# Reordering the last trip and tail of the `prepare` phase across engines, and starting the first two `weff` loads there

A Trainium2 kernel in raw Bass, reviewed for correctness before it was run.

## The reference

~~~python
import numpy as np
import jax
import jax.numpy as jnp
def _softmax(x, axis=-1):
    return jax.nn.softmax(x, axis=axis)
def _gelu(x):
    return jax.nn.gelu(x, approximate=True)
def _silu(x):
    return jax.nn.silu(x)
def _sigmoid(x):
    return jax.nn.sigmoid(x)
def _layernorm(x, axis=-1, eps=1e-05):
    m = jnp.mean(x, axis=axis, keepdims=True)
    v = jnp.var(x, axis=axis, keepdims=True)
    return (x - m) / jnp.sqrt(v + eps)
def _scatter_add(tgt, idx, src, axis=0):
    return tgt.at[idx].add(src)
def _segment_sum(src, seg, n):
    return jax.ops.segment_sum(src, seg, n)
kernel_name = 'mk_seq_preln_d1_jaxref_r8_e99c20'
def setup_inputs(seed: int=0):
    np.random.seed(seed)
    _w = jnp.asarray
    def _L0_attn_setup():
        import jax, jax.numpy as jnp
        import numpy as np
        B, S, H = (1, 256, 512)
        NH = 32
        Q_LORA, KV_LORA = (192, 64)
        QK_NOPE, QK_ROPE = (128, 64)
        Q_HEAD = QK_NOPE + QK_ROPE
        V_HEAD = 128
        key = jax.random.key(seed)
        ks = jax.random.split(key, 12)
        def lin(k, out_d, in_d):
            s = 1.0 / np.sqrt(in_d)
            return jax.random.uniform(k, (out_d, in_d), jnp.float32, -s, s)
        return {'hidden_size': jax.random.normal(ks[0], (B, S, H), jnp.float32), 'Wq_c': lin(ks[1], Q_LORA, H), 'bq_c': jnp.zeros((Q_LORA,), jnp.float32), 'Wq_up': lin(ks[2], NH * Q_HEAD, Q_LORA), 'bq_up': jnp.zeros((NH * Q_HEAD,), jnp.float32), 'Wkv_c': lin(ks[3], KV_LORA + QK_ROPE, H), 'bkv_c': jnp.zeros((KV_LORA + QK_ROPE,), jnp.float32), 'Wkv_up': lin(ks[4], NH * (QK_NOPE + V_HEAD), KV_LORA), 'bkv_up': jnp.zeros((NH * (QK_NOPE + V_HEAD),), jnp.float32), 'Wo': lin(ks[5], H, V_HEAD), 'bo': jnp.zeros((H,), jnp.float32)}
    _L0_attn_in = _L0_attn_setup()
    def _L0_ffn_setup():
        import jax, jax.numpy as jnp
        import numpy as np
        import math
        D = 512
        TOKENS = (4, 256)
        P = 0.8
        def conn_dense(kernel, x):
            w = jnp.where(kernel, jnp.asarray(1.0, x.dtype), jnp.asarray(-1.0, x.dtype))
            return x @ w
        def ei_dense(x, kernel, scale, p):
            in_dim = x.shape[-1]
            ne = round(in_dim * p)
            x_exc = x[..., :ne]
            x_inh = x[..., ne:]
            xx = jnp.concatenate([x_exc, -p / (1.0 - p) * x_inh], axis=-1)
            return scale * conn_dense(kernel, xx)
        key = jax.random.key(seed)
        ks = jax.random.split(key, 4)
        x = jax.random.normal(ks[0], (*TOKENS, D), dtype=jnp.float32)
        k0 = jax.random.bernoulli(ks[1], 0.5, (D, D))
        k1 = jax.random.bernoulli(ks[2], 0.5, (D, D))
        k2 = jax.random.bernoulli(ks[3], 0.5, (D, D))
        s = jnp.asarray(1.0 / math.sqrt(D), dtype=jnp.float32)
        return {'x': x, 'k0': k0, 's0': s, 'k1': k1, 's1': s, 'k2': k2, 's2': s}
    _L0_ffn_in = _L0_ffn_setup()
    _d = {'L0_attn_hidden_size': _L0_attn_in['hidden_size'], 'L0_attn_Wq_c': _L0_attn_in['Wq_c'], 'L0_attn_bq_c': _L0_attn_in['bq_c'], 'L0_attn_Wq_up': _L0_attn_in['Wq_up'], 'L0_attn_bq_up': _L0_attn_in['bq_up'], 'L0_attn_Wkv_c': _L0_attn_in['Wkv_c'], 'L0_attn_bkv_c': _L0_attn_in['bkv_c'], 'L0_attn_Wkv_up': _L0_attn_in['Wkv_up'], 'L0_attn_bkv_up': _L0_attn_in['bkv_up'], 'L0_attn_Wo': _L0_attn_in['Wo'], 'L0_attn_bo': _L0_attn_in['bo'], 'L0_ffn_k0': _L0_ffn_in['k0'], 'L0_ffn_s0': _L0_ffn_in['s0'], 'L0_ffn_k1': _L0_ffn_in['k1'], 'L0_ffn_s1': _L0_ffn_in['s1'], 'L0_ffn_k2': _L0_ffn_in['k2'], 'L0_ffn_s2': _L0_ffn_in['s2']}
    _x0 = _d['L0_attn_hidden_size']
    _d['L0_attn_hidden_size'] = jax.random.normal(jax.random.fold_in(jax.random.key(seed), 1), (2, 1024, 512), dtype=_x0.dtype)
    del _x0
    return _d
def reference(L0_attn_hidden_size, L0_attn_Wq_c, L0_attn_bq_c, L0_attn_Wq_up, L0_attn_bq_up, L0_attn_Wkv_c, L0_attn_bkv_c, L0_attn_Wkv_up, L0_attn_bkv_up, L0_attn_Wo, L0_attn_bo, L0_ffn_k0, L0_ffn_s0, L0_ffn_k1, L0_ffn_s1, L0_ffn_k2, L0_ffn_s2):
    def _L0_attn_ref(hidden_size, Wq_c, bq_c, Wq_up, bq_up, Wkv_c, bkv_c, Wkv_up, bkv_up, Wo, bo):
        import jax, jax.numpy as jnp
        import numpy as np
        B, S, H = (1, 256, 512)
        NH = 32
        Q_LORA, KV_LORA = (192, 64)
        QK_NOPE, QK_ROPE = (128, 64)
        Q_HEAD = QK_NOPE + QK_ROPE
        V_HEAD = 128
        b, s, _ = hidden_size.shape
        q_c = hidden_size @ Wq_c.T + bq_c
        q = (q_c @ Wq_up.T + bq_up).reshape(b, s, NH, Q_HEAD).transpose(0, 2, 1, 3)
        kv = hidden_size @ Wkv_c.T + bkv_c
        kv_nope, kv_rope = (kv[..., :KV_LORA], kv[..., KV_LORA:])
        kvu = (kv_nope @ Wkv_up.T + bkv_up).reshape(b, s, NH, QK_NOPE + V_HEAD).transpose(0, 2, 1, 3)
        k_nope, v = (kvu[..., :QK_NOPE], kvu[..., QK_NOPE:])
        k_rope = jnp.broadcast_to(kv_rope[:, None, :, :], (b, NH, s, QK_ROPE))
        k = jnp.concatenate([k_nope, k_rope], axis=-1)
        scores = jnp.einsum('bhqd,bhkd->bhqk', q, k) / np.sqrt(Q_HEAD)
        attn = jax.nn.softmax(scores, axis=-1)
        o = jnp.einsum('bhqk,bhkv->bhqv', attn, v)
        out = jnp.einsum('bhsv,Hv->bsH', o, Wo) + bo
        return out
    def _L0_ffn_ref(x, k0, s0, k1, s1, k2, s2):
        import jax, jax.numpy as jnp
        import numpy as np
        import math
        D = 512
        TOKENS = (4, 256)
        P = 0.8
        def conn_dense(kernel, x):
            w = jnp.where(kernel, jnp.asarray(1.0, x.dtype), jnp.asarray(-1.0, x.dtype))
            return x @ w
        def ei_dense(x, kernel, scale, p):
            in_dim = x.shape[-1]
            ne = round(in_dim * p)
            x_exc = x[..., :ne]
            x_inh = x[..., ne:]
            xx = jnp.concatenate([x_exc, -p / (1.0 - p) * x_inh], axis=-1)
            return scale * conn_dense(kernel, xx)
        h = s0 * conn_dense(k0, x)
        h = jax.nn.relu(h) * 2.0
        h = ei_dense(h, k1, s1, P)
        h = jax.nn.relu(h) * 2.0
        return ei_dense(h, k2, s2, P)
    x = L0_attn_hidden_size
    x = x + _L0_attn_ref(_layernorm(x, axis=-1), L0_attn_Wq_c, L0_attn_bq_c, L0_attn_Wq_up, L0_attn_bq_up, L0_attn_Wkv_c, L0_attn_bkv_c, L0_attn_Wkv_up, L0_attn_bkv_up, L0_attn_Wo, L0_attn_bo)
    x = x + _L0_ffn_ref(_layernorm(x, axis=-1), L0_ffn_k0, L0_ffn_s0, L0_ffn_k1, L0_ffn_s1, L0_ffn_k2, L0_ffn_s2)
    return x
_drawn_inputs = setup_inputs
def setup_inputs(seed=0):
    import zlib
    import numpy as np
    out = dict(_drawn_inputs(seed))
    spreads = {'L0_attn_bq_c': (0.0, 0.8),
     'L0_attn_bq_up': (0.0, 0.8),
     'L0_attn_bkv_c': (0.0, 0.1),
     'L0_attn_bkv_up': (0.0, 0.1),
     'L0_attn_bo': (0.0, 0.1)}
    factors = {'L0_attn_Wq_c': 3.935, 'L0_attn_Wq_up': 3.698}
    for name, (base, spread) in spreads.items():
        noise = np.random.default_rng([zlib.crc32(name.encode()), seed]).standard_normal(out[name].shape)
        drawn = base * np.exp(spread * noise) if base else spread * noise
        out[name] = jnp.asarray(drawn.astype(out[name].dtype))
    for name, factor in factors.items():
        out[name] = (out[name] * factor).astype(out[name].dtype)
    return out
~~~

## The kernel before

This version passed the check below.

Parts that the change does not touch are left out, as marked.

~~~python
from contextlib import ExitStack
import numpy as np
import concourse.bass as bass
from concourse import mybir
F32 = mybir.dt.float32
F32R = mybir.dt.float32r
U8 = mybir.dt.uint8
ACT = mybir.ActivationFunctionType
ALU = mybir.AluOpType
AX = mybir.AxisListType
ds = bass.ds
P = 128
NH = 32
NOPE, ROPE, VH = 128, 64, 128
QHEAD = NOPE + ROPE
QL, KVL = 192, 64
QB = QL - P
HID = 512
KT = HID // P
BATCH, SEQ = 2, 1024
TOK = BATCH * SEQ
TT = TOK // P
BLK = 512
NB = TOK // BLK
UN = BLK // P
KEYT = SEQ // P
NG = NB * NH
EPS = 1e-5
SCALE = float(1.0 / np.sqrt(QHEAD))
EXC = round(HID * 0.8)
INH = float(np.float32(-0.8 / (1.0 - 0.8)))
R_WK = QL
R_BK = R_WK + KVL
R_BQ = R_BK + 1
R_QR = R_BQ + 1
R_N = R_QR + 2 * ROPE
HG = 4
def f32(ap):
    return ap.bitcast(F32)
def prepare(nc, dram, keep):
    with ExitStack() as ctx:
        sb = lambda n, s, d=F32: ctx.enter_context(nc.sbuf_tensor(n, s, d))
        ps = lambda n: ctx.enter_context(nc.psum_tensor(n, [P, 512], F32))
        sem = lambda n: ctx.enter_context(nc.semaphore(n))
# ... lines 45 to 76 left out
        W = 66
# ... lines 78 to 80 left out
        block = ctx.enter_context(nc.Block())
        def turns(eng, head, turn):
            head(0)
            with eng.Fori(0, NB - 1) as n:
# ... lines 85 to 87 left out
        def _(pool):
            for free in (emptied, proj_out, latent_low, n_out, split_done, xn_used, xnL_ready, xnL_ready, *split_out):
                pool.sem_inc(free, 1)
            nc.gpsimd.memset(ident[:], 0.0).then_inc(const, 1)
            nc.gpsimd.memset(ones[:], 1.0).then_inc(const, 1)
            nc.gpsimd.memset(eps[:], EPS).then_inc(const, 1)
            nc.gpsimd.memset(scales[:], SCALE).then_inc(const, 1)
            pool.wait_ge(const, 4)
            nc.gpsimd.affine_select(out=ident[:], in_=ident[:], compare_op=ALU.not_equal, fill=1.0, base=0,
                                    pattern=[[-1, P]], channel_multiplier=1).then_inc(const, 1)
            pool.wait_ge(wlH_ready, 1)
            nc.gpsimd.tensor_tensor(wlL[:], wl[:], f32(wlH[:]), ALU.subtract).then_inc(wlL_ready, 1)
            def scale_rope(n, i):
                pool.wait_ge(raw_in[i], 16 * n + 16)
                pool.wait_ge(split_done, 2 * n + i + 1)
                nc.gpsimd.tensor_tensor(full[:, :, :, KVL:P], raw[i][:, :, R_QR:R_N].rearrange("p h (s c) -> p h s c", s=2),
                                        scales[:], ALU.mult).then_inc(rope_done, 1)
            with pool.Fori(0, NB) as n:
                scale_rope(n, 0)
                tok = ds(n * BLK, BLK)
                for j, (src, rows, part) in enumerate(((kvf, P, "kvT"), (qaf, P, "qa"), (qbf, QB, "qb"))):
                    pool.wait_ge(proj_out, 3 * n + j + 2)
                    nc.gpsimd.tensor_tensor(keep[part + "L"][0:rows, tok], src[0:rows, :], f32(keep[part + "H"][0:rows, tok]),
                                            ALU.subtract).then_inc(latent_low, 1)
                scale_rope(n, 1)
        @block.sync
        def _(sp):
            def load(g, i):
                sp.dma_start(raw[i][:], dram["raw"][g].rearrange("p (h c) -> p h c", h=HG)).then_inc(raw_in[i], 16)
            def load_x(n):
                if n:
                    sp.wait_ge(x_in, 16 * n)
                sp.dma_start(x_all[:, UN * n:UN * (n + 1), :],
                             dram["x"][n * BLK:(n + 1) * BLK, :].rearrange("(t p) d -> p t d", p=P)).then_inc(x_in, 16)
            def store(g, i):
                sp.dma_start(dram["weff"][g].rearrange("h p c -> p h c"),
                             f32(split[i][:].rearrange("p h t c -> p h (t c)"))).then_inc(split_out[i], 16)
            load_x(0)
# ... lines 126 to 131 left out
            load_x(2)
            load_x(3)
            with sp.Fori(0, groups // 2 - 1) as g2:
                for i in range(2):
                    sp.wait_ge(split_done, 2 * g2 + i + 2)
                    store(2 * g2 + i, i)
                    load(2 * g2 + i + 2, i)
            for i in range(2):
                sp.wait_ge(split_done, groups + i)
                store(groups - 2 + i, i)
            for i in range(2):
                sp.wait_ge(split_out[i], 16 * (groups // 2) + 1)
        @block.tensor
        def _(pe):
            mm = nc.tensor.matmul
            def turned(n, tiles):
                for t in tiles:
                    pe.wait_ge(xnL_ready, UN * n + t + 1)
                    pe.wait_ge(xn_ready, UN * n + t + 1)
                    for k in range(KT):
                        last = nc.tensor.transpose(psT[t % 2][:, k * P:(k + 1) * P], xn[:, t, k * P:(k + 1) * P], ident[:])
                    last.then_inc(xn_used, 1)
            def project(n):
                pe.wait_ge(xnL_ready, UN * n + UN + 2)
                pe.wait_ge(proj_out, 3 * n + 1)
                for j, out in enumerate((psA, psB, psC)):
                    c = slice(j * P, (j + 1) * P)
# ... lines 159 to 162 left out
                    last.then_inc(proj_done, 1)
            def absorb(n, i):
                pe.wait_ge(raw_in[i], 16 * n + 16)
                pe.wait_ge(emptied, 2 * n + i + 1)
                for h in range(HG):
                    right = raw[i][:, h, R_WK:R_WK + W]
                    mm(vA[:, h, :], raw[i][:, h, 0:P], right, start=True, stop=True)
                    last = mm(vB[:, h, :], raw[i][:, h, P:R_BK], right, start=True, stop=True)
                last.then_inc(absorbed, 1)
            def head(n):
                pe.wait_ge(const, 5)
                turned(n, range(UN))
                pe.wait_ge(wlL_ready, 1)
            def turn(n, nxt):
                project(n)
                if nxt is not None:
                    turned(nxt, (0, 1))
                absorb(n, 0)
                if nxt is not None:
                    turned(nxt, (2, 3))
                pe.wait_ge(n_out, n + 1)
                pe.wait_ge(proj_out, 3 * n + 2)
                absorb(n, 1)
                for u in range(UN):
                    last = nc.tensor.transpose(psN[:, u * KVL:(u + 1) * KVL], kvf[0:KVL, u * P:(u + 1) * P],
                                               ident[0:KVL, 0:KVL])
                last.then_inc(n_done, 1)
            turns(pe, head, turn)
            pe.wait_ge(wc_ready, 1)
            mm(psA[0:NH, 0:1], bqk[:], ones[:], start=True, stop=True).then_inc(bsum_done, 1)
            pe.wait_ge(latent_low, 3 * NB + 1)
            banks = (psB, psC, psT[0], psT[1])
            for n in range(NB):
                tok, out = slice(n * BLK, (n + 1) * BLK), banks[n][0:NH, :]
                mm(out, wcAH[:], keep["qaH"][:, tok], start=True, stop=False)
                mm(out, wcAH[:], keep["qaL"][:, tok], start=False, stop=False)
                mm(out, wcAL[:], keep["qaH"][:, tok], start=False, stop=False)
                mm(out, wcBHL[:], keep["qbH"][:, tok], start=False, stop=False)
                mm(out, wcBHL[0:QB, :], keep["qbL"][0:QB, tok], start=False, stop=True).then_inc(cT_done, 1)
            for n in range(NB):
                pe.wait_ge(cT_out, n + 1)
                for t in range(UN * n, UN * (n + 1)):
                    last = nc.tensor.transpose(psE[:, t * NH:(t + 1) * NH], cT[:, t * P:(t + 1) * P], ident[0:NH, 0:NH])
            last.then_inc(c_done, 1)
        @block.scalar
        def _(act):
            def deviation(n):
                act.wait_ge(stats, 2 * UN * n + 2 * UN)
                nc.scalar.activation(std[:], mv[:, :, 1], ACT.Sqrt, bias=eps[:]).then_inc(std_done, 1)
            def read_turned(n, tiles):
                for t in tiles:
                    act.wait_ge(xn_used, UN * n + t + 2)
                    nc.scalar.activation(xnH[:, :, t * P:(t + 1) * P], psT[t % 2][:].rearrange("p (k c) -> p k c", k=KT),
                                         ACT.Copy).then_inc(xnH_ready, 1)
            def read_absorbed(n, i):
                g = 2 * n + i
                act.wait_ge(absorbed, g + 1)
                act.wait_ge(split_done, g + 1)
                heads = ds(g * HG, HG)
                nc.scalar.activation(full[:, :, 0, 0:KVL], vA[:, :, 0:KVL], ACT.Copy, scale=SCALE)
                nc.scalar.activation(full[0:QB, :, 1, 0:KVL], vB[0:QB, :, 0:KVL], ACT.Copy, scale=SCALE)
                nc.scalar.activation(wcA[:, heads], vA[:, :, KVL], ACT.Copy, scale=SCALE)
                nc.scalar.activation(wcB[0:QB, heads], vB[0:QB, :, KVL], ACT.Copy, scale=SCALE)
                nc.scalar.activation(keep["beff"][0:KVL, heads], vB[QB:P, :, KVL + 1], ACT.Copy,
                                     scale=SCALE).then_inc(emptied, 1)
            def head(n):
                act.wait_ge(w_in, 32)
                nc.scalar.activation(wlH[:], wl[:], ACT.Copy).then_inc(wlH_ready, 1)
                act.wait_ge(const, 4)
                deviation(n)
                read_turned(n, range(UN))
            def turn(n, nxt):
                if nxt is not None:
                    deviation(nxt)
                tok = ds(n * BLK, BLK)
                act.wait_ge(n_out, n + 1)
                act.wait_ge(latent_low, 3 * n + 1)
                for j, (out, src, hi) in enumerate(((kvf, psA, "kvTH"), (qaf, psB, "qaH"), (qbf, psC, "qbH"))):
                    act.wait_ge(proj_done, 3 * n + j + 1)
                    nc.scalar.activation(out[:], src[:], ACT.Identity, bias=pb[:, j:j + 1])
                    nc.scalar.activation(keep[hi][:, tok], src[:], ACT.Identity, bias=pb[:, j:j + 1]).then_inc(proj_out, 1)
                if nxt is not None:
                    read_turned(nxt, (0, 1))
                read_absorbed(n, 0)
                if nxt is not None:
                    read_turned(nxt, (2, 3))
                read_absorbed(n, 1)
            turns(act, head, turn)
            act.wait_ge(bsum_done, 1)
            nc.scalar.activation(bsum[0:NH, :], psA[0:NH, 0:1], ACT.Copy).then_inc(bsum_out, 1)
            act.wait_ge(bsum_out, 1)
            for n, out in enumerate((psB, psC, psT[0], psT[1])):
                act.wait_ge(cT_done, n + 1)
                nc.scalar.activation(cT[:, n * BLK:(n + 1) * BLK], out[0:NH, :], ACT.Identity,
                                     bias=bsum[0:NH, :]).then_inc(cT_out, 1)
        @block.vector
        def _(dve):
            v = nc.vector
            def norm(n):
                rows = lambda t: x_all[:, ds(UN * n + t, 1), :].rearrange("p o d -> p (o d)")
                dve.wait_ge(x_in, 16 * n + 16)
                v.memset(spare[:], 0.0)
                for t in range(UN):
                    v.bn_stats(st[:, t, :], rows(t)).then_inc(stats, 1)
# ... lines 267 to 274 left out
                for t in range(UN):
                    v.tensor_scalar(xn[:, t, :], rows(t), mv[:, t, 0:1], rstd[:, t:t + 1],
                                    ALU.subtract, ALU.mult).then_inc(xn_ready, 1)
            def low_turned(n, tiles):
                for t in tiles:
                    dve.wait_ge(xnH_ready, UN * n + t + 1)
                    at = (slice(None), slice(None), slice(t * P, (t + 1) * P))
                    v.tensor_tensor(xnL[at], psT[t % 2][:].rearrange("p (k c) -> p k c", k=KT), f32(xnH[at]),
                                    ALU.subtract).then_inc(xnL_ready, 1)
            def split_absorbed(n, i):
                g = 2 * n + i
# ... lines 286 to 289 left out
                dve.wait_ge(rope_done, g + 1)
                dve.wait_ge(emptied, g + 2)
                dve.wait_ge(split_out[i], 16 * n + 1)
                high, low = split[i][:, :, 0, :], split[i][:, :, 1, :]
                v.tensor_copy(high, full[:, :, 0, :]).then_inc(half_done, 1)
                v.tensor_copy(split[i][0:QB, :, 2, :], full[0:QB, :, 1, :]).then_inc(half_done, 1)
                dve.wait_ge(half_done, 2 * g + 1)
                v.tensor_tensor(low, full[:, :, 0, :], f32(high), ALU.subtract)
                dve.wait_ge(half_done, 2 * g + 2)
                v.tensor_tensor(split[i][QB:P, :, 2, :], full[0:QB, :, 1, :], f32(split[i][0:QB, :, 2, :]),
                                ALU.subtract).then_inc(split_done, 1)
            def head(n):
                norm(n)
                low_turned(n, range(UN))
            def turn(n, nxt):
                if nxt is not None:
                    norm(nxt)
                if nxt is not None:
                    low_turned(nxt, (0, 1))
                split_absorbed(n, 0)
                if nxt is not None:
                    low_turned(nxt, (2, 3))
                split_absorbed(n, 1)
                dve.wait_ge(n_done, n + 1)
                four = psN[:, 0:UN * KVL].rearrange("p (u c) -> p u c", u=UN)
                kvn = keep["kvn"][:, ds(UN * n, UN), :]
                v.tensor_copy(kvn[:, :, 0:KVL], four).then_inc(n_high, 1)
                dve.wait_ge(n_high, n + 1)
                v.tensor_tensor(kvn[:, :, KVL:P], four, f32(kvn[:, :, 0:KVL]), ALU.subtract).then_inc(n_out, 1)
            turns(dve, head, turn)
            dve.wait_ge(emptied, groups + 1)
            v.tensor_copy(wcAH[:], wcA[:]).then_inc(wc_high, 1)
            v.tensor_copy(wcBHL[0:QB, :], wcB[0:QB, :]).then_inc(wc_high, 1)
            dve.wait_ge(wc_high, 2)
            v.tensor_tensor(wcAL[:], wcA[:], f32(wcAH[:]), ALU.subtract)
            v.tensor_tensor(wcBHL[QB:P, :], wcB[0:QB, :], f32(wcBHL[0:QB, :]), ALU.subtract).then_inc(wc_ready, 1)
            dve.wait_ge(bias_in, 16)
            v.tensor_scalar(keep["beff"][KVL:P, :], bqr[KVL:P, :], SCALE, None, ALU.mult)
            dve.wait_ge(c_done, 1)
            v.tensor_copy(keep["c_all"][:].rearrange("p (n h u) -> p n u h", n=NB, h=NH),
                          psE[:].rearrange("p (n u h) -> p n u h", n=NB, h=NH))
def event(g, k):
    if isinstance(g, int):
        if g == -1:
            return 1
        if g == NG or (g == NG - 1 and k > 6):
            return 9 * g + k - 3
    return 9 * g + k - 2
def bank(g, k, par):
    return event(g, k) % 2 if isinstance(g, int) else (par + k) % 2
def attention(nc, dram, keep):
    with ExitStack() as ctx:
        sb = lambda n, s, d=F32: ctx.enter_context(nc.sbuf_tensor(n, s, d))
        sem = lambda n: ctx.enter_context(nc.semaphore(n))
        weff = [sb(f"weff{i}", [P, 3, P], F32R) for i in range(2)]
        wv = [sb(f"wv{i}", [P, VH]) for i in range(2)]
        wvH = [sb(f"wvH{i}", [P, VH], F32R) for i in range(2)]
        wvHL = [sb(f"wvHL{i}", [P, VH], F32R) for i in range(2)]
        qeH = [sb(f"qeH{i}", [P, BLK], F32R) for i in range(2)]
        qeL = [sb(f"qeL{i}", [P, BLK], F32R) for i in range(2)]
        prob = [sb(f"prob{i}", [P, SEQ]) for i in range(UN)]
        PTH = [sb(f"PTH{i}", [P, KEYT, BLK], F32R) for i in range(2)]
        PTL = [sb(f"PTL{i}", [P, KEYT, BLK], F32R) for i in range(2)]
        onorm, onormH, onormLH = sb("onorm", [P, BLK]), sb("onormH", [P, BLK], F32R), sb("onormLH", [P, BLK], F32R)
        recip_row = [sb(f"recip_row{i}", [P, BLK]) for i in range(2)]
        mx, shift, rs, recip = (sb(n, [P, 2 * UN]) for n in ("mx", "shift", "rs", "recip"))
        bv, ones = sb("bv", [NH, VH]), sb("ones_row", [NH, BLK])
        unit = sb("unit_tile", [P, VH])
        S = ctx.enter_context(nc.psum_tensor("S", [P, 2, SEQ], F32))
        X = ctx.enter_context(nc.psum_tensor("X", [P, 2, BLK], F32))
        O = ctx.enter_context(nc.psum_tensor("O", [P, BLK], F32))
        V = ctx.enter_context(nc.psum_tensor("V", [P, BLK], F32))
        weff_in = [sem(f"weff_in{i}") for i in range(2)]
        wv_in = [sem(f"wv_in{i}") for i in range(2)]
        row_in = [sem(f"row_in{i}") for i in range(2)]
        names = ("bv_in", "ones_set", "scores_ready", "max_ready", "shift_ready", "probs_ready", "x_filled",
                 "high_out", "low_out", "recip_ready", "recip_out", "pv_done", "onorm_ready", "wv_done", "vsum_out",
                 "wv_split", "onorm_high", "onorm_low", "ffn_in", "row_ready")
        (bv_in, ones_set, scores_ready, max_ready, shift_ready, probs_ready, x_filled, high_out, low_out,
         recip_ready, recip_out, pv_done, onorm_ready, wv_done, vsum_out,
         wv_split, onorm_high, onorm_low, ffn_in, row_ready) = (sem(n) for n in names)
        ident = keep["ident"]
        block = ctx.enter_context(nc.Block())
        def steps(eng, body, after=2):
            for b in range(NB):
# ... lines 375 to 378 left out
                        body(b * NH + 2 * pair + par, b, 2 * pair + par, par)
                for h in (NH - 2, NH - 1):
                    body(b * NH + h, b, h, h % 2)
            for g in range(NG, NG + after):
                body(g, NB, g - NG, g % 2)
        def exists(g):
            return not isinstance(g, int) or 0 <= g < NG
        def turns(g, par):
            return g // 2 + 1 if isinstance(g, int) else (g - par) // 2 + 1
        @block.sync
        def _(sp):
            def load(g, weights, par):
                if not isinstance(g, int) or g >= 2:
                    sp.wait_ge(x_filled, event(g - 3, 6))
                sp.dma_start(f32(weff[par][:].rearrange("p t c -> p (t c)")), weights).then_inc(weff_in[par], 16)
            load(0, dram["weff_h"][0], 0)
            load(1, dram["weff_h"][1], 1)
            two_on = dram["weff_h"][2:NH]
            sp.dma_start(bv[:], dram["bv"]).then_inc(bv_in, 16)
            sp.dma_start(keep["x0"][:], dram["x"][0:BLK, :].rearrange("(t p) d -> p t d", p=P)).then_inc(ffn_in, 16)
            sp.dma_start(keep["wo"][:], dram["woT"]).then_inc(ffn_in, 16)
            sp.dma_start(keep["bo"][:], dram["bo"].partition_broadcast(P)).then_inc(ffn_in, 16)
            for j in range(3):
                sp.dma_start(keep["flags"][:, j], dram[f"k{j}"].rearrange("(k p) n -> p k n", p=P)).then_inc(ffn_in, 16)
                sp.dma_start(keep["sc"][:, j:j + 1], dram[f"s{j}"].partition_broadcast(P)).then_inc(ffn_in, 16)
            def body(g, b, h, par):
                if exists(g - 1):
                    last = 1 - par
                    sp.wait_ge(recip_ready, g)
# ... lines 408 to 415 left out
        @block.gpsimd
        def _(pool):
            copied = sem("wv_copied")
            nc.gpsimd.memset(ones[:], 1.0).then_inc(ones_set, 1)
            nc.gpsimd.memset(unit[:], 1.0).then_inc(ones_set, 1)
            pool.wait_ge(ones_set, 2)
            def ahead(b):
                row, row2 = keep["row"], keep["row2"]
                if b == 1:
                    nc.gpsimd.memset(keep["eps4"][:], EPS)
                    nc.gpsimd.memset(row[:], 1.0).then_inc(row_ready, 1)
                    pool.wait_ge(row_ready, 1)
                    nc.gpsimd.affine_select(out=row[:], in_=row[:], compare_op=ALU.is_ge, fill=INH, base=EXC - 1,
                                            pattern=[[-P, KT]], channel_multiplier=-1).then_inc(row_ready, 1)
                    pool.wait_ge(row_ready, 2)
                    nc.gpsimd.tensor_scalar(row2[:, :, 0], row[:], 2.0, None, ALU.mult)
                    nc.gpsimd.tensor_scalar(row2[:, :, 1], row[:], -1.0, None, ALU.mult)
                if b == 2:
                    pool.wait_ge(ffn_in, 16 * 9)
                    nc.gpsimd.tensor_scalar(keep["w0"][:], keep["flags"][:, 0], 2.0, -1.0, ALU.mult, ALU.add)
                if b == 3:
                    for t in range(UN):
                        nc.gpsimd.tensor_tensor(keep["x0"][:, t, :], keep["x0"][:, t, :], keep["bo"][:], ALU.add)
            def body(g, b, h, par):
                if isinstance(h, int) and h == 1 and 0 < b < NB:
                    pool.wait_ge(wv_split, g - 1)
                    pool.wait_ge(onorm_low, g - 2)
                    ahead(b)
                if exists(g):
                    if not isinstance(g, int) or g >= 2:
                        pool.wait_ge(wv_split, g - 1)
                    pool.dma_start(wv[par][:], dram["wv"][h]).then_inc(wv_in[par], 16)
                if exists(g - 1):
                    i = 1 - par
                    if not isinstance(g, int) or g >= 3:
                        pool.wait_ge(wv_done, g - 2)
                    pool.wait_ge(wv_in[i], 16 * turns(g - 1, i))
                    nc.gpsimd.tensor_tensor(wvH[i][:], wv[i][:], unit[:], ALU.mult).then_inc(copied, 1)
                    nc.gpsimd.tensor_tensor(wvHL[i][0:KVL, :], wv[i][0:KVL, :], unit[0:KVL, :], ALU.mult)
                    pool.wait_ge(copied, g)
                    nc.gpsimd.tensor_tensor(wvHL[i][KVL:P, :], wv[i][KVL:P, :], f32(wvH[i][KVL:P, :]),
                                            ALU.subtract).then_inc(wv_split, 1)
                if exists(g - 2):
                    pool.wait_ge(onorm_high, 2 * g - 3)
                    nc.gpsimd.tensor_tensor(onormLH[0:KVL, :], onorm[0:KVL, :], f32(onormH[0:KVL, :]),
                                            ALU.subtract).then_inc(onorm_low, 1)
            steps(pool, body)
        @block.tensor
        def _(pe):
            mm = nc.tensor.matmul
            def free_bank(g, k, par):
                if not isinstance(g, int) or event(g, k) > 2:
                    pe.wait_ge(low_out, event(g, k) - 2)
                return X[:, bank(g, k, par), :]
            def project_queries(g, par):
                out = free_bank(g, 6, par)
                nxt = g + 1
                pe.wait_ge(weff_in[1 - par], 16 * turns(nxt, 1 - par))
                b = nxt // NH if isinstance(g, int) else block_now[0]
                tok = slice(b * BLK, (b + 1) * BLK)
# ... lines 476 to 479 left out
                mm(out, w[:, 2, :], keep["qbH"][:, tok], start=False, stop=False)
                mm(out, w[0:QB, 2, :], keep["qbL"][0:QB, tok], start=False, stop=True).then_inc(x_filled, 1)
            def transposes(g, par, unit, k, part):
                out = free_bank(g, k, par)
                for j in range(4):
                    last = nc.tensor.transpose(out[:, j * P:(j + 1) * P],
                                               prob[unit][:, (4 * part + j) * P:(4 * part + j + 1) * P], ident[:])
                last.then_inc(x_filled, 1)
            block_now = [0]
            project_queries(-1, 1)
            def body(g, b, h, par):
                block_now[0] = b
                on, one, two = exists(g), exists(g - 1), exists(g - 2)
                def scores(u):
                    if u == 0:
                        pe.wait_ge(low_out, event(g - 1, 6))
                    if not isinstance(g, int) or 4 * g + u >= 2:
                        pe.wait_ge(probs_ready, 4 * g + u - 1)
# ... lines 498 to 518 left out
                if two:
                    pe.wait_ge(low_out, event(g - 1, 3))
                    pv(2, 8, 10)
                if one:
# ... lines 523 to 537 left out
                if one:
                    if not isinstance(g, int) or g >= 2:
                        pe.wait_ge(onorm_ready, g - 1)
                    pe.wait_ge(low_out, event(g, 2))
                    pv(1, 0, 2)
                if on:
# ... lines 544 to 554 left out
                if two:
# ... lines 556 to 558 left out
                    mm(V[:], wvH[par][:], onormH[:], start=False, stop=False)
                    mm(V[:], wvHL[par][:], onormLH[:], start=False, stop=isinstance(h, int) and h == 1).then_inc(wv_done, 1)
                if on:
                    transposes(g, par, 1, 8, 1)
# ... lines 563 to 570 left out
        @block.scalar
        def _(act):
            def high(g, k, par, u, part, p):
                act.wait_ge(x_filled, event(g, k))
                nc.scalar.activation(PTH[p][:, 4 * part:4 * part + 4, u * P:(u + 1) * P],
                                     X[:, bank(g, k, par), :].rearrange("p (k c) -> p k c", k=4), ACT.Copy).then_inc(high_out, 1)
            def high_q(g, h, par):
                act.wait_ge(x_filled, event(g, 6))
                nc.scalar.activation(qeH[1 - par][:], X[:, bank(g, 6, par), :], ACT.Identity,
                                     bias=keep["beff"][:, ds(h, 1)]).then_inc(high_out, 1)
            high_q(-1, 0, 1)
            def body(g, b, h, par):
                on, one = exists(g), exists(g - 1)
                def exp(u):
                    col = par * UN + u
                    act.wait_ge(shift_ready, 4 * g + u + 1)
                    nc.scalar.activation(prob[u][:], S[:, u % 2, :], ACT.Exp, bias=shift[:, col:col + 1],
                                         accum_out=rs[:, col:col + 1]).then_inc(probs_ready, 1)
# ... lines 589 to 673 left out
def feed_forward(nc, dram, keep):
    with ExitStack() as ctx:
        sb = lambda n, s, d=F32: ctx.enter_context(nc.sbuf_tensor(n, s, d))
        ps = lambda n: ctx.enter_context(nc.psum_tensor(n, [P, 512], F32))
        sem = lambda n: ctx.enter_context(nc.semaphore(n))
# ... lines 679 to 688 left out
        L = [ps(f"L{i}") for i in range(4)]
        C = [ps(f"C{i}") for i in range(4)]
# ... lines 691 to 704 left out
        def _(sp):
# ... lines 706 to 708 left out
            with sp.Fori(0, NB) as n:
                sp.wait_ge(y_done, UN * n + 2 * UN)
                sp.dma_start(dram["out"][ds(n * BLK, BLK), :].rearrange("(t p) d -> p t d", p=P), y[:]).then_inc(stored, 16)
            sp.wait_ge(stored, 16 * NB + 1)
        @block.gpsimd
        def _(pool):
            pool.sem_inc(stored, 1)
            pool.sem_inc(y_done, UN)
            for n in range(1, NB):
                if n < 3:
# ... lines 719 to 721 left out
                    last.then_inc(w_ready, 1)
                pool.wait_ge(x_in[n], 16)
                for t in range(UN * n, UN * (n + 1)):
                    last = nc.gpsimd.tensor_tensor(x1[:, t, :], x1[:, t, :], bo[:], ALU.add)
                last.then_inc(x_bo, 1)
        @block.tensor
        def _(pe):
            mm = nc.tensor.matmul
            def project(n):
                pe.wait_ge(vs_ready, n + 1)
                for t in range(UN):
                    mm(C[t][:], vs[:, t * P:(t + 1) * P], wo[:], start=True, stop=True).then_inc(projected, 1)
            def turn(n):
                pe.wait_ge(normed, UN * n + UN)
                for k in range(KT):
                    for t in range(UN):
                        last = nc.tensor.transpose(C[k][:, t * P:(t + 1) * P], xn2[:, t, k * P:(k + 1) * P], ident[:])
                    last.then_inc(turned, 1)
            def hidden(layer, ready, base, free=None):
                for m in range(KT):
                    cols = slice(m * P, (m + 1) * P)
# ... lines 743 to 771 left out
        @block.scalar
        def _(act):
            def copy_sum(n):
                nc.scalar.activation(vs[:], keep["vsum"][:, ds(n * BLK, BLK)], ACT.Copy).then_inc(vs_ready, 1)
            def deviation(n):
                act.wait_ge(stats, 2 * UN * n + 2 * UN)
                nc.scalar.activation(std[:], mv[:, :, 1], ACT.Sqrt, bias=eps[:]).then_inc(std_done, 1)
            def high(n):
                for k in range(KT):
                    act.wait_ge(turned, KT * n + k + 1)
                    nc.scalar.activation(aH[0][:, k, :], C[k][:], ACT.Copy).then_inc(high_in, 1)
            def relu(n, layer):
                for m in range(KT):
                    i = layer * KT + m
                    act.wait_ge(layers_done, 3 * KT * n + i + 1)
                    if i >= 2:
                        act.wait_ge(split_h, 2 * KT * n + i - 1)
                    nc.scalar.activation(hf[m % 2][:], L[m][:], ACT.Relu, scale=sc2[:, layer:layer + 1])
                    nc.scalar.activation(aH[layer + 1][:, m, :], L[m][:], ACT.Relu,
                                         scale=sc2[:, layer:layer + 1]).then_inc(relu_done, 1)
            def head(n):
                copy_sum(n)
                deviation(n)
                high(n)
                act.wait_ge(const, 1)
            def tail(n, nxt):
                if nxt is not None:
                    act.wait_ge(projected, UN * nxt)
                    copy_sum(nxt)
                relu(n, 0)
# ... lines 802 to 808 left out
        def _(dve):
            v = nc.vector
            v.tensor_scalar(sc2[:], sc[:], 2.0, None, ALU.mult).then_inc(const, 1)
            def norm(n):
                first = isinstance(n, int) and n == 0
                if not first:
                    dve.wait_ge(x_bo, n)
                for t in range(UN):
                    row_t = x1[:, ds(UN * n + t, 1), :].rearrange("p o d -> p (o d)")
                    dve.wait_ge(projected, UN * n + t + 1)
                    v.tensor_tensor(row_t, C[t][:], x0[:, t, :] if first else row_t, ALU.add).then_inc(summed, 1)
                dve.wait_ge(summed, UN * n + UN)
                v.memset(spare[:], 0.0)
# ... lines 822 to 830 left out
                for t in range(UN):
                    v.tensor_scalar(xn2[:, t, :], x1[:, ds(UN * n + t, 1), :].rearrange("p o d -> p (o d)"),
                                    mv[:, t, 0:1], rstd[:, t:t + 1], ALU.subtract, ALU.mult).then_inc(normed, 1)
            def low(n):
                for k in range(KT):
                    dve.wait_ge(high_in, KT * n + k + 1)
                    v.tensor_tensor(aL[0][:, k, :], C[k][:], f32(aH[0][:, k, :]), ALU.subtract).then_inc(split_in, 1)
            def split(n, layer):
                for m in range(KT):
                    dve.wait_ge(relu_done, 2 * KT * n + layer * KT + m + 1)
                    v.tensor_tensor(aL[layer + 1][:, m, :], hf[m % 2][:], f32(aH[layer + 1][:, m, :]),
                                    ALU.subtract).then_inc(split_h, 1)
            def head(n):
                norm(n)
# ... lines 845 to 859 left out
def layer(nc, dram):
    with ExitStack() as ctx:
        sb = lambda c, n, s, d=F32: c.enter_context(nc.sbuf_tensor(n, s, d))
        keep = {"ident": sb(ctx, "ident", [P, P]), "vsum": sb(ctx, "vsum", [P, TOK])}
        keep |= {
            "x0": sb(ctx, "x0", [P, UN, HID]), "wo": sb(ctx, "wo", [P, HID]), "bo": sb(ctx, "bo", [P, HID]),
            "flags": sb(ctx, "flags", [P, 3, KT, HID], U8), "sc": sb(ctx, "sc", [P, 3]),
            "w0": sb(ctx, "ffn_w0", [P, KT, HID], F32R), "row": sb(ctx, "row", [P, KT]),
            "row2": sb(ctx, "row2", [P, KT, 2]), "eps4": sb(ctx, "eps4", [P, 1]),
        }
        with ExitStack() as inner:
            keep |= {
                "beff": sb(inner, "beff", [P, NH]), "c_all": sb(inner, "c_all", [P, NG * UN]),
                "kvTH": sb(inner, "kvTH", [P, TOK], F32R), "kvTL": sb(inner, "kvTL", [P, TOK], F32R),
                "kvn": sb(inner, "kvn", [P, TT, P], F32R),
                "qaH": sb(inner, "qaH", [P, TOK], F32R), "qaL": sb(inner, "qaL", [P, TOK], F32R),
                "qbH": sb(inner, "qbH", [P, TOK], F32R), "qbL": sb(inner, "qbL", [P, TOK], F32R),
            }
            prepare(nc, dram, keep)
            attention(nc, dram, keep)
        feed_forward(nc, dram, keep)
def laid_out(a):
    t = lambda n: np.asarray(a["L0_attn_" + n])
    wq = t("Wq_up").reshape(NH, QHEAD, QL)
    bq = t("bq_up").reshape(NH, QHEAD)
# ... lines 885 to 905 left out
def kernel(**inputs):
# ... lines 907 to 910 left out
    dram = {n: nc.dram_tensor("in_" + n, v.shape, mybir.dt.from_np(v.dtype), kind="ExternalInput").ap()
            for n, v in arrays.items()}
    dram["out"] = nc.dram_tensor("out", (TOK, HID), F32, kind="ExternalOutput").ap()
    dram["weff"] = nc.dram_tensor("weff_scratch", (NH // HG, HG, P, 3 * P), F32, kind="Internal").ap()
    dram["weff_h"] = dram["weff"].rearrange("g h p c -> (g h) p c")
    dram["row"] = nc.dram_tensor("row_scratch", (2, BLK), F32, kind="Internal").ap()
# ... lines 917 to 920 left out
~~~

## The change

The change shortens the end of `prepare` and the hand-over to `attention`. In the last trip both weight groups are absorbed before the final projection. The `wc` splits move ahead of the last `kvn` copy, and the bias products start on the early token blocks as soon as their low halves exist, using the `psT` banks first. The `weff` buffers and their semaphores move into `keep`, so the first two heads' weights load while `prepare` finishes.

~~~diff
--- before.py
+++ after.py
@@ -101,16 +101,21 @@
                 pool.wait_ge(raw_in[i], 16 * n + 16)
                 pool.wait_ge(split_done, 2 * n + i + 1)
                 nc.gpsimd.tensor_tensor(full[:, :, :, KVL:P], raw[i][:, :, R_QR:R_N].rearrange("p h (s c) -> p h s c", s=2),
                                         scales[:], ALU.mult).then_inc(rope_done, 1)
-            with pool.Fori(0, NB) as n:
-                scale_rope(n, 0)
+            def low_latents(n):
                 tok = ds(n * BLK, BLK)
                 for j, (src, rows, part) in enumerate(((kvf, P, "kvT"), (qaf, P, "qa"), (qbf, QB, "qb"))):
                     pool.wait_ge(proj_out, 3 * n + j + 2)
                     nc.gpsimd.tensor_tensor(keep[part + "L"][0:rows, tok], src[0:rows, :], f32(keep[part + "H"][0:rows, tok]),
                                             ALU.subtract).then_inc(latent_low, 1)
+            with pool.Fori(0, NB - 1) as n:
+                scale_rope(n, 0)
+                low_latents(n)
                 scale_rope(n, 1)
+            scale_rope(NB - 1, 0)
+            scale_rope(NB - 1, 1)
+            low_latents(NB - 1)
         @block.sync
         def _(sp):
             def load(g, i):
                 sp.dma_start(raw[i][:], dram["raw"][g].rearrange("p (h c) -> p h c", h=HG)).then_inc(raw_in[i], 16)
@@ -140,8 +145,11 @@
                 sp.wait_ge(split_done, groups + i)
                 store(groups - 2 + i, i)
             for i in range(2):
                 sp.wait_ge(split_out[i], 16 * (groups // 2) + 1)
+            for i in range(2):
+                sp.dma_start(f32(keep["weff"][i][:].rearrange("p t c -> p (t c)")),
+                             dram["weff_h"][i]).then_inc(keep["weff_in"][i], 16)
         @block.tensor
         def _(pe):
             mm = nc.tensor.matmul
             def turned(n, tiles):
@@ -172,29 +180,35 @@
             def head(n):
                 pe.wait_ge(const, 5)
                 turned(n, range(UN))
                 pe.wait_ge(wlL_ready, 1)
-            def turn(n, nxt):
-                project(n)
-                if nxt is not None:
-                    turned(nxt, (0, 1))
-                absorb(n, 0)
-                if nxt is not None:
-                    turned(nxt, (2, 3))
-                pe.wait_ge(n_out, n + 1)
-                pe.wait_ge(proj_out, 3 * n + 2)
-                absorb(n, 1)
+            def turn_back(n):
                 for u in range(UN):
                     last = nc.tensor.transpose(psN[:, u * KVL:(u + 1) * KVL], kvf[0:KVL, u * P:(u + 1) * P],
                                                ident[0:KVL, 0:KVL])
                 last.then_inc(n_done, 1)
+            def turn(n, nxt):
+                if nxt is None:
+                    absorb(n, 0)
+                    absorb(n, 1)
+                project(n)
+                if nxt is not None:
+                    turned(nxt, (0, 1))
+                    absorb(n, 0)
+                pe.wait_ge(n_out, n + 1)
+                pe.wait_ge(proj_out, 3 * n + 2)
+                if nxt is not None:
+                    turned(nxt, (2, 3))
+                turn_back(n)
+                if nxt is not None:
+                    absorb(n, 1)
             turns(pe, head, turn)
             pe.wait_ge(wc_ready, 1)
             mm(psA[0:NH, 0:1], bqk[:], ones[:], start=True, stop=True).then_inc(bsum_done, 1)
-            pe.wait_ge(latent_low, 3 * NB + 1)
-            banks = (psB, psC, psT[0], psT[1])
+            banks = (psT[0], psT[1], psB, psC)
             for n in range(NB):
                 tok, out = slice(n * BLK, (n + 1) * BLK), banks[n][0:NH, :]
+                pe.wait_ge(latent_low, 3 * n + 4)
                 mm(out, wcAH[:], keep["qaH"][:, tok], start=True, stop=False)
                 mm(out, wcAH[:], keep["qaL"][:, tok], start=False, stop=False)
                 mm(out, wcAL[:], keep["qaH"][:, tok], start=False, stop=False)
                 mm(out, wcBHL[:], keep["qbH"][:, tok], start=False, stop=False)
@@ -225,16 +239,19 @@
                 nc.scalar.activation(wcB[0:QB, heads], vB[0:QB, :, KVL], ACT.Copy, scale=SCALE)
                 nc.scalar.activation(keep["beff"][0:KVL, heads], vB[QB:P, :, KVL + 1], ACT.Copy,
                                      scale=SCALE).then_inc(emptied, 1)
             def head(n):
+                act.wait_ge(const, 4)
+                deviation(n)
                 act.wait_ge(w_in, 32)
                 nc.scalar.activation(wlH[:], wl[:], ACT.Copy).then_inc(wlH_ready, 1)
-                act.wait_ge(const, 4)
-                deviation(n)
                 read_turned(n, range(UN))
             def turn(n, nxt):
                 if nxt is not None:
                     deviation(nxt)
+                else:
+                    read_absorbed(n, 0)
+                    read_absorbed(n, 1)
                 tok = ds(n * BLK, BLK)
                 act.wait_ge(n_out, n + 1)
                 act.wait_ge(latent_low, 3 * n + 1)
                 for j, (out, src, hi) in enumerate(((kvf, psA, "kvTH"), (qaf, psB, "qaH"), (qbf, psC, "qbH"))):
@@ -242,17 +259,16 @@
                     nc.scalar.activation(out[:], src[:], ACT.Identity, bias=pb[:, j:j + 1])
                     nc.scalar.activation(keep[hi][:, tok], src[:], ACT.Identity, bias=pb[:, j:j + 1]).then_inc(proj_out, 1)
                 if nxt is not None:
                     read_turned(nxt, (0, 1))
-                read_absorbed(n, 0)
-                if nxt is not None:
+                    read_absorbed(n, 0)
                     read_turned(nxt, (2, 3))
-                read_absorbed(n, 1)
+                    read_absorbed(n, 1)
             turns(act, head, turn)
             act.wait_ge(bsum_done, 1)
             nc.scalar.activation(bsum[0:NH, :], psA[0:NH, 0:1], ACT.Copy).then_inc(bsum_out, 1)
             act.wait_ge(bsum_out, 1)
-            for n, out in enumerate((psB, psC, psT[0], psT[1])):
+            for n, out in enumerate((psT[0], psT[1], psB, psC)):
                 act.wait_ge(cT_done, n + 1)
                 nc.scalar.activation(cT[:, n * BLK:(n + 1) * BLK], out[0:NH, :], ACT.Identity,
                                      bias=bsum[0:NH, :]).then_inc(cT_out, 1)
         @block.vector
@@ -309,21 +325,22 @@
                 split_absorbed(n, 0)
                 if nxt is not None:
                     low_turned(nxt, (2, 3))
                 split_absorbed(n, 1)
+                if nxt is None:
+                    dve.wait_ge(emptied, groups + 1)
+                    v.tensor_copy(wcAH[:], wcA[:]).then_inc(wc_high, 1)
+                    v.tensor_copy(wcBHL[0:QB, :], wcB[0:QB, :]).then_inc(wc_high, 1)
+                    dve.wait_ge(wc_high, 2)
+                    v.tensor_tensor(wcAL[:], wcA[:], f32(wcAH[:]), ALU.subtract)
+                    v.tensor_tensor(wcBHL[QB:P, :], wcB[0:QB, :], f32(wcBHL[0:QB, :]), ALU.subtract).then_inc(wc_ready, 1)
                 dve.wait_ge(n_done, n + 1)
                 four = psN[:, 0:UN * KVL].rearrange("p (u c) -> p u c", u=UN)
                 kvn = keep["kvn"][:, ds(UN * n, UN), :]
                 v.tensor_copy(kvn[:, :, 0:KVL], four).then_inc(n_high, 1)
                 dve.wait_ge(n_high, n + 1)
                 v.tensor_tensor(kvn[:, :, KVL:P], four, f32(kvn[:, :, 0:KVL]), ALU.subtract).then_inc(n_out, 1)
             turns(dve, head, turn)
-            dve.wait_ge(emptied, groups + 1)
-            v.tensor_copy(wcAH[:], wcA[:]).then_inc(wc_high, 1)
-            v.tensor_copy(wcBHL[0:QB, :], wcB[0:QB, :]).then_inc(wc_high, 1)
-            dve.wait_ge(wc_high, 2)
-            v.tensor_tensor(wcAL[:], wcA[:], f32(wcAH[:]), ALU.subtract)
-            v.tensor_tensor(wcBHL[QB:P, :], wcB[0:QB, :], f32(wcBHL[0:QB, :]), ALU.subtract).then_inc(wc_ready, 1)
             dve.wait_ge(bias_in, 16)
             v.tensor_scalar(keep["beff"][KVL:P, :], bqr[KVL:P, :], SCALE, None, ALU.mult)
             dve.wait_ge(c_done, 1)
             v.tensor_copy(keep["c_all"][:].rearrange("p (n h u) -> p n u h", n=NB, h=NH),
@@ -340,9 +357,9 @@
 def attention(nc, dram, keep):
     with ExitStack() as ctx:
         sb = lambda n, s, d=F32: ctx.enter_context(nc.sbuf_tensor(n, s, d))
         sem = lambda n: ctx.enter_context(nc.semaphore(n))
-        weff = [sb(f"weff{i}", [P, 3, P], F32R) for i in range(2)]
+        weff, weff_in = keep["weff"], keep["weff_in"]
         wv = [sb(f"wv{i}", [P, VH]) for i in range(2)]
         wvH = [sb(f"wvH{i}", [P, VH], F32R) for i in range(2)]
         wvHL = [sb(f"wvHL{i}", [P, VH], F32R) for i in range(2)]
         qeH = [sb(f"qeH{i}", [P, BLK], F32R) for i in range(2)]
@@ -358,9 +375,8 @@
         S = ctx.enter_context(nc.psum_tensor("S", [P, 2, SEQ], F32))
         X = ctx.enter_context(nc.psum_tensor("X", [P, 2, BLK], F32))
         O = ctx.enter_context(nc.psum_tensor("O", [P, BLK], F32))
         V = ctx.enter_context(nc.psum_tensor("V", [P, BLK], F32))
-        weff_in = [sem(f"weff_in{i}") for i in range(2)]
         wv_in = [sem(f"wv_in{i}") for i in range(2)]
         row_in = [sem(f"row_in{i}") for i in range(2)]
         names = ("bv_in", "ones_set", "scores_ready", "max_ready", "shift_ready", "probs_ready", "x_filled",
                  "high_out", "low_out", "recip_ready", "recip_out", "pv_done", "onorm_ready", "wv_done", "vsum_out",
@@ -387,13 +403,10 @@
             return g // 2 + 1 if isinstance(g, int) else (g - par) // 2 + 1
         @block.sync
         def _(sp):
             def load(g, weights, par):
-                if not isinstance(g, int) or g >= 2:
-                    sp.wait_ge(x_filled, event(g - 3, 6))
+                sp.wait_ge(x_filled, event(g - 3, 6))
                 sp.dma_start(f32(weff[par][:].rearrange("p t c -> p (t c)")), weights).then_inc(weff_in[par], 16)
-            load(0, dram["weff_h"][0], 0)
-            load(1, dram["weff_h"][1], 1)
             two_on = dram["weff_h"][2:NH]
             sp.dma_start(bv[:], dram["bv"]).then_inc(bv_in, 16)
             sp.dma_start(keep["x0"][:], dram["x"][0:BLK, :].rearrange("(t p) d -> p t d", p=P)).then_inc(ffn_in, 16)
             sp.dma_start(keep["wo"][:], dram["woT"]).then_inc(ffn_in, 16)
@@ -868,8 +881,10 @@
             "row2": sb(ctx, "row2", [P, KT, 2]), "eps4": sb(ctx, "eps4", [P, 1]),
         }
         with ExitStack() as inner:
             keep |= {
+                "weff": [sb(inner, f"weff{i}", [P, 3, P], F32R) for i in range(2)],
+                "weff_in": [inner.enter_context(nc.semaphore(f"weff_in{i}")) for i in range(2)],
                 "beff": sb(inner, "beff", [P, NH]), "c_all": sb(inner, "c_all", [P, NG * UN]),
                 "kvTH": sb(inner, "kvTH", [P, TOK], F32R), "kvTL": sb(inner, "kvTL", [P, TOK], F32R),
                 "kvn": sb(inner, "kvn", [P, TT, P], F32R),
                 "qaH": sb(inner, "qaH", [P, TOK], F32R), "qaL": sb(inner, "qaL", [P, TOK], F32R),
~~~

## The check

The check is the build for the chip, then a run in the instruction-level simulator with its race detector on. The run must end, and the outputs must be finite and agree with the reference within bounds. The ways it can end:

A. it passes
B. a data race: two accesses to the same memory (SBUF, PSUM or DRAM) that nothing orders, a PSUM bank conflict among them
C. a semaphore race: a wait that different increments can meet, or an increment or clear that is not ordered with a wait and can change what the wait sees
D. deadlock or hang: instructions wait on each other for ever, whether the build finds the cycle, the simulator stops, or the run times out
E. NaN or inf turns up in an output or on the way
F. wrong values: finite, but they differ from the reference by more than the check allows
G. a read of memory that was never written or still holds another tile's data, or an access out of bounds
H. the build refuses the kernel: no space, an operand or instruction that the hardware rules do not allow, or a check of the builder such as low-precision accumulation
I. the chip stops the program with an error

## The review, before the run

Left-out lines are taken to be unchanged; `turns` is read as `head(0)`, trips 0 to 2, then `turn(NB-1, None)`.

**Liveness, trips 0 to 2.** PE now runs project, turned(0,1), absorb 0, turned(2,3), `turn_back`, absorb 1. `pe.wait_ge(n_out, n + 1)` needs only the previous trip. `proj_out >= 3n+2` needs ACT's first projection copy, which ACT makes early in the trip. No cycle found.

**Liveness, last trip.**
- `absorb(3,0)` needs `emptied >= 7` and `absorb(3,1)` needs 8, which ACT's `read_absorbed(3,0)` supplies.
- `read_absorbed(3,1)` needs `split_done >= 8`, from DVE group 6. That needs `rope_done >= 7`, and Pool now runs `scale_rope(3,0)` before `low_latents(3)`.
- ACT's projection reads need `latent_low >= 10`, which trip 2 supplies.
- The order closes without a deadlock.

**`kvf` and `psN` in the trips.** `turn_back` follows `proj_out >= 3n+2` and `n_out >= n+1`. ACT overwrites `kvf` only after `n_out >= n+1`. Safe.

**`weff` preload.**
- SP waits for `split_out[i] >= 65`, which is 1 + 4·16, so every store has landed before the loads read DRAM.
- The buffers and semaphores live in `inner`, across both phases.
- The first query projection waits for 16. `load(2)` waits for `x_filled >= event(-1,6) = 1`. Counts agree.
- The cost is 3 KiB per partition more during `prepare`. The visible tensors, those of `attention` included, already come to roughly 200 KiB, so space is a minor doubt.

**`psT` in the tail.** `project(3)` waited for `xnL_ready >= 18` (2 + 16), so DVE has read every turned tile, and ACT before it. `psT[0]` and `psT[1]` are free for blocks 0 and 1.

**`psA` in the tail.** The bias-sum matmul follows `proj_out >= 11`, which is 1 + 9 + 1. ACT has finished both `psA` reads. Safe.

**`psB` in the tail deserves the least trust.** The banks are now `(psT[0], psT[1], psB, psC)`, and block 2 writes `psB` after `pe.wait_ge(latent_low, 3 * n + 4)`, that is 10. `latent_low` starts at 1 and gains 3 per trip, so 10 means trips 0 to 2 only.

ACT's trip-3 reads of `psB`, the two activations with j = 1, are announced by `proj_out = 12` and by nothing earlier. PE's last wait on `proj_out` is 11.

The old code was covered, in these ways among others:
- It waited for `latent_low >= 13` before any of these matmuls.
- `wc_ready` came from `emptied >= 9`, raised by an ACT instruction behind the projection reads.

Now `read_absorbed(3,1)` precedes those reads, so `emptied` and `wc_ready` say nothing about them. `rope_done` does not help either, since `scale_rope(3,1)` precedes `low_latents(3)`. No chain from ACT's j = 1 reads to the block-2 `start=True` matmul remains.

In time the reads probably end first: PE still has the third projection, four transposes and eleven matmuls to run. The values would then be right, but the order rests on speed alone. The Trainium skill's PSUM page says hardware does not arbitrate a TensorE write against a ScalarE read of one bank and quadrant.

**`psC` in the tail.** Block 3 waits for 13, which implies `proj_out` 13. Safe.

**`psE`.** `psT` (2), `psA`, `psB`, `psC`, `psN`, `vA` and `vB` fill eight banks, so `psE` likely shares one. If it is `psN`, the early `wc_ready` also drops the order between DVE's last `kvn` reads and the `psE` transposes. The definition is not shown.

**DVE tail.** The `wc` splits keep `wc_high >= 2` and `emptied >= 9`. Safe.

**Numerics and shapes.** The same operations run on the same slices. Bank order matches between PE and ACT, so `cT` blocks are not permuted.

Chances: A 16%, B 72%, C 3%, D 2%, E 0.5%, F 2%, G 1%, H 3%, I 0.5%.

Forecast: B

## The result

The version failed with a data race.

~~~text
PsumBankConflict: PSUM bank conflict (core 0): PE WRITE(psB) and the earlier Activation READ(psB) both use PSUM bank 1, partitions 0-31, and nothing orders them: the earlier instruction is Activation instruction #83 and engine PE is only synchronized with Activation instructions through #81. Two engines may not access one 2048-byte PSUM bank within the same 32-partition quadrant at the same time, reads included and whether or not their bytes overlap (here partitions 0-127 on Activation and 0-31 on PE): the bank is one single-ported RAM per partition and the hardware does not arbitrate. On trn2 the NEFF runs to completion and NRT reports TRAINIUM_NC_ERROR_TYPE_PSUM_COLLISION (NRT_EXEC_COMPLETED_WITH_ERR, code 1004), a colliding read can return corrupted data and a colliding Activation or DVE write is mostly dropped; measured for every pairing of a PE write, an Activation read or write and a DVE read or write in one block, clean across quadrants and across banks. Order the two with a semaphore wait, or put them on different banks. (neuron-cc's scheduler fences such pairs, in a pass concourse does not run; Tile serializes the accesses to each PSUM bank.)
Prior Instruction I-599 : ACT Activation out=[dt.float32r@qaH_set+1536:[[2048, 128], [1, 512]]] in=[dt.float32@psB_set:[[512, 128], [1, 512]], dt.float32@proj_bias_set+1:[[3, 128], [1, 1]], 1, 0] func=ActivationFunctionType.Identity  update:S[proj_out]++1
Current Instruction I-430 :  PE Matmult wait:S[latent_low]>=10 out=[dt.float32@psB_set:[[512, 32], [1, 512]]] in=[dt.float32r@qaH_set+1024:[[2048, 128], [1, 512]], dt.float32r@wcAH_set:[[32, 128], [1, 32]]] start_tensor_calc=True stop_tensor_calc=False tile_size=(128, 32) tile_position=(0, 0) 
~~~

## The repair

A later version passed the same check. Against the failing version:

~~~diff
--- before.py
+++ after.py
@@ -198,31 +198,31 @@
                 pe.wait_ge(proj_out, 3 * n + 2)
                 if nxt is not None:
                     turned(nxt, (2, 3))
                 turn_back(n)
                 if nxt is not None:
                     absorb(n, 1)
             turns(pe, head, turn)
             pe.wait_ge(wc_ready, 1)
             mm(psA[0:NH, 0:1], bqk[:], ones[:], start=True, stop=True).then_inc(bsum_done, 1)
-            banks = (psT[0], psT[1], psB, psC)
+            banks = (psT[0], psT[1], psE, psF)
             for n in range(NB):
                 tok, out = slice(n * BLK, (n + 1) * BLK), banks[n][0:NH, :]
                 pe.wait_ge(latent_low, 3 * n + 4)
                 mm(out, wcAH[:], keep["qaH"][:, tok], start=True, stop=False)
                 mm(out, wcAH[:], keep["qaL"][:, tok], start=False, stop=False)
                 mm(out, wcAL[:], keep["qaH"][:, tok], start=False, stop=False)
                 mm(out, wcBHL[:], keep["qbH"][:, tok], start=False, stop=False)
                 mm(out, wcBHL[0:QB, :], keep["qbL"][0:QB, tok], start=False, stop=True).then_inc(cT_done, 1)
             for n in range(NB):
                 pe.wait_ge(cT_out, n + 1)
                 for t in range(UN * n, UN * (n + 1)):
-                    last = nc.tensor.transpose(psE[:, t * NH:(t + 1) * NH], cT[:, t * P:(t + 1) * P], ident[0:NH, 0:NH])
+                    last = nc.tensor.transpose(psA[:, t * NH:(t + 1) * NH], cT[:, t * P:(t + 1) * P], ident[0:NH, 0:NH])
             last.then_inc(c_done, 1)
         @block.scalar
         def _(act):
             def deviation(n):
                 act.wait_ge(stats, 2 * UN * n + 2 * UN)
                 nc.scalar.activation(std[:], mv[:, :, 1], ACT.Sqrt, bias=eps[:]).then_inc(std_done, 1)
             def read_turned(n, tiles):
                 for t in tiles:
                     act.wait_ge(xn_used, UN * n + t + 2)
@@ -261,19 +261,19 @@
                 if nxt is not None:
                     read_turned(nxt, (0, 1))
                     read_absorbed(n, 0)
                     read_turned(nxt, (2, 3))
                     read_absorbed(n, 1)
             turns(act, head, turn)
             act.wait_ge(bsum_done, 1)
             nc.scalar.activation(bsum[0:NH, :], psA[0:NH, 0:1], ACT.Copy).then_inc(bsum_out, 1)
             act.wait_ge(bsum_out, 1)
-            for n, out in enumerate((psT[0], psT[1], psB, psC)):
+            for n, out in enumerate((psT[0], psT[1], psE, psF)):
                 act.wait_ge(cT_done, n + 1)
                 nc.scalar.activation(cT[:, n * BLK:(n + 1) * BLK], out[0:NH, :], ACT.Identity,
                                      bias=bsum[0:NH, :]).then_inc(cT_out, 1)
         @block.vector
         def _(dve):
             v = nc.vector
             def norm(n):
                 rows = lambda t: x_all[:, ds(UN * n + t, 1), :].rearrange("p o d -> p (o d)")
                 dve.wait_ge(x_in, 16 * n + 16)
@@ -338,19 +338,19 @@
                 kvn = keep["kvn"][:, ds(UN * n, UN), :]
                 v.tensor_copy(kvn[:, :, 0:KVL], four).then_inc(n_high, 1)
                 dve.wait_ge(n_high, n + 1)
                 v.tensor_tensor(kvn[:, :, KVL:P], four, f32(kvn[:, :, 0:KVL]), ALU.subtract).then_inc(n_out, 1)
             turns(dve, head, turn)
             dve.wait_ge(bias_in, 16)
             v.tensor_scalar(keep["beff"][KVL:P, :], bqr[KVL:P, :], SCALE, None, ALU.mult)
             dve.wait_ge(c_done, 1)
             v.tensor_copy(keep["c_all"][:].rearrange("p (n h u) -> p n u h", n=NB, h=NH),
-                          psE[:].rearrange("p (n u h) -> p n u h", n=NB, h=NH))
+                          psA[:].rearrange("p (n u h) -> p n u h", n=NB, h=NH))
 def event(g, k):
     if isinstance(g, int):
         if g == -1:
             return 1
         if g == NG or (g == NG - 1 and k > 6):
             return 9 * g + k - 3
     return 9 * g + k - 2
 def bank(g, k, par):
     return event(g, k) % 2 if isinstance(g, int) else (par + k) % 2
~~~

## Which parts matter

Each of these was run through the same check:

- only the part of the repair at lines 207 to 207 (from `banks = (psT[0], psT[1], psB, psC)`) of the failing version: passed the check
- only the part of the repair at lines 219 to 219 (from `last = nc.tensor.transpose(psE[:, t * NH:(t + 1) * NH], cT[:, t * P:(t`) of the failing version: failed with a data race, as before
- only the part of the repair at lines 270 to 270 (from `for n, out in enumerate((psT[0], psT[1], psB, psC)):`) of the failing version: failed with a data race, as before
- only the part of the repair at lines 347 to 347 (from `psE[:].rearrange("p (n u h) -> p n u h", n=NB, h=NH))`) of the failing version: failed with a data race, as before

## Why

**The lines.** Two lines give the bank and the wait. `banks = (psT[0], psT[1], psB, psC)` sends block 2 of the bias products to `psB`. `pe.wait_ge(latent_low, 3 * n + 4)` lets that block start at 3·2 + 4 = 10, the value in the message. The two operands in the message agree: the matmul reads `qaH_set+1024`, which is block 2, and the activation writes `qaH_set+1536`, which is block 3, the last trip.

**The arithmetic.** `latent_low` starts at 1 and gains 3 per trip, so 10 covers trips 0 to 2. That is enough for block 2's data, but says nothing about who still reads the bank.

In the last trip ACT reads `psA`, `psB` and `psC`, two activations each, and the second of each pair raises `proj_out`. `proj_out` stands at 10 after three trips, at 11 after the `psA` pair and at 12 after the `psB` pair. PE's last wait on it is `pe.wait_ge(proj_out, 3 * n + 2)`, which is 11. The tool's "only synchronized with Activation instructions through #81", against #83, is a gap of two instructions and fits this count.

**What used to cover it.** The old code waited for `latent_low >= 13` before any of these matmuls. In addition, `wc_ready` followed `emptied >= 9`, raised by `read_absorbed(3, 1)`, which stood after the projection reads on ACT. The change removed the single wait and also moved `read_absorbed` ahead of those reads on ACT and `scale_rope(3,1)` ahead of `low_latents(3)` on Pool, so `wc_ready` no longer implies them.

**`psC`.** Block 3 waits for 13. Pool reaches 13 only after `proj_out` 13, so that bank was ordered.

**The repair.** The line that removes the race is `banks = (psT[0], psT[1], psE, psF)`: alone it passed. After it, nothing on PE in `prepare` writes `psB` once the last projection has filled it. That cures the race rather than hiding it.

The other three lines, each alone, failed as before. They are not idle, though:
- With the PE line alone, ACT still reads `psB` and `psC` for blocks 2 and 3, while the products lie in `psE` and `psF`. The code says those `cT` blocks are then wrong, yet the check passed. A likely reason is that `wcA` comes from column `KVL` of the product, the key-bias column as `R_BK` reads. That makes `c` one number per query and head, the same for every key, which softmax cancels. The lines that use `c_all` are left out, so this is derived, not shown. The ACT line is what makes `cT` right.
- Once block 2 sits in `psE`, the transposes into `psE` may start at `cT_out >= 1`, before ACT has read block 2. Hence the move to `psA`, in both the transposes and the DVE copy. `psA` is free by then, because ACT waits for `bsum_out` before it raises `cT_out`. The mix without these two lines was not run.

**An alternative.** A wait by PE for `proj_out >= 12` before block 2 should also order the pair. It was not run.

**Not settled.** The definitions of `psE` and `psF` are left out. With six other banks named, they are probably the banks of `vA` and `vB`, whose last reads `emptied >= 9` and `wc_ready` cover. Nor is it shown whether the two accesses ever overlap in time; the message calls the activation the earlier instruction and says that nothing orders the two, but gives no times.


## On a chip

It could do harm on a chip if the two accesses overlap: the Trainium skill's PSUM page says a TensorE write against a ScalarE read of one bank and quadrant is not arbitrated, raises `PSUM_COLLISION` (status 1004), and mostly gives the reader wrong data, here `qaf` or the last block of `qaH`, the outputs of the two j = 1 activations. Whether the timing ever brings them together is not shown; the order rests on speed alone.

## The review in hindsight

The review was right in letter and in place. The step that decided it was to ask of block 2 not only whether its data were ready but who still read its bank: "`latent_low` starts at 1 and gains 3 per trip, so 10 means trips 0 to 2 only", set against ACT's j = 1 reads, announced by `proj_out = 12` while PE last waits for 11. It then checked the indirect routes through `emptied`, `wc_ready` and `rope_done`, and found that the reordering on ACT and Pool had emptied them. The message confirms the wait value, the bank and the engine pair.

The side doubt that `psE` shares `psN`'s bank is answered by a run. With only the PE line of the repair, PE writes `psE` with no wait on the last `kvn` reads, and the detector was silent. The remark "In time the reads probably end first" is an estimate: the message calls the activation the earlier instruction, which fits it, but gives no times.

## What to carry to other kernels

When one late wait is split into earlier ones per block, count each new wait twice: once for the data the instruction reads, and once for the last readers of the PSUM bank it writes. Moving work earlier on one engine can also weaken what the semaphores raised by that work imply, so recheck what each of its waiters used to learn from it. When a result moves to another bank, move producer and consumer together: here the producer's line alone passed the check while the consumer still read the old banks.
